# Channel attention with row normalisation and expert-choice mixture-of-experts feed-forward

A Trainium2 kernel in raw Bass, and a series of changes to it. Each change is traced through the code, then its result is given.

The kernel is one software pipeline: every engine runs `for c in range(LAST)` over images and `for t in range(NI)` over steps, and `item` picks, from a lag constant, the image and row group that a stage handles at that step. SP loads chunks into the four-slot ring `xa` and stores finished chunks out of `U`, which holds two images; TensorE, VectorE, ScalarE and GpSimd normalise rows, build the channel-attention matrix, apply it, and score the tokens for 64 experts. For each segment VectorE finds the best 8 tokens and their indices, to which ScalarE adds the segment's offset on the way into `CD`, and the `pick` matmuls bring the candidates together in `MB`. After the last image the space of `U` is handed out again by `place` to views for the gather, pooling and expert stages. Semaphores order the engines, among them one per stage in `S` and `R_`, one per DMA slot, and `s_tail` and `s_prep` for the hand-over of `U`.

## The inputs

The reference program's inputs, by name, type and shape:

~~~text
x: float32 [16, 128, 128, 128]
L0_conv_wq: float32 [128, 128]
L0_conv_bq: float32 [128]
L0_conv_wk: float32 [128, 128]
L0_conv_bk: float32 [128]
L0_conv_wv: float32 [128, 128]
L0_conv_bv: float32 [128]
L0_conv_wo: float32 [128, 128]
L0_conv_bo: float32 [128]
L0_conv_gamma: float32 [128]
L0_conv_beta: float32 [128]
L0_ffn_gate_w: float32 [64, 128]
L0_ffn_gate_b: float32 [64]
L0_ffn_weight1: float32 [64, 129, 512]
L0_ffn_weight2: float32 [64, 513, 128]
~~~

## The kernel

This version passes the check below. Parts that the changes do not touch are left out, as marked.

~~~python
from contextlib import ExitStack
import concourse.bass as bass
from concourse import mybir
F32 = mybir.dt.float32
U32 = mybir.dt.uint32
ALU = mybir.AluOpType
ACT = mybir.ActivationFunctionType
AX = mybir.AxisListType.X
P = 128
W = 128
TI = 4
NI = P // TI
IC = 4
NK = NI // IC
TC = TI * IC
CW = TC * W
IW = TI * W
XR = 4
NO = 3
HEADS = 8
E = 64
K = 8
EPS_C, EPS_O, EPS_T = 1e-6, 1e-5, 1e-5
SI = 8
NS = NI // SI
SW = SI * TI // 2 * P
HID = 512
HC = HID // P
L_LOAD, L_BNA, L_RA, L_NMU, L_U, L_TRU, L_UT, L_GRAM = 0, 6, 10, 11, 12, 14, 15, 16
S_G, S_A1, S_ATT, S_WP, S_MT = 48, 50, 51, 53, 54
L_MY, L_BNO, L_RO, L_Y, L_BETA, L_ACC = 55, 56, 57, 59, 60, 64
L_BNZ, L_STORE, L_RZ, L_ZN = 67, 67, 71, 72
L_TRZ, L_ZT, L_LOG, L_LTE = 73, 74, 75, 76
L_MAX, L_MAXI, L_EXP = 85, 87, 88
S_CROSS, S_TOP, S_TEXP, S_FIN = 113, 114, 115, 116
S_GATH, S_POOL, STEP = 71, 73, 1
def program(nc, x, wq, bq, wk, bk, wv, wo, gamma, beta, gate_w, gate_b, w1, w2, out):
    NB = x.shape[0]
    HW = x.shape[2] * x.shape[3]
    SCALE = float(HW) ** -0.5
    LAST = NB + 3
# ... lines 42 to 45 left out
    with ExitStack() as ctx:
        def sb(name, shape, dt=F32):
            return ctx.enter_context(nc.sbuf_tensor(name, shape, dt))
        def bank(name):
            return ctx.enter_context(nc.psum_tensor(name, [P, 512], F32))
        def sem(name):
            return ctx.enter_context(nc.semaphore(name))
        U = sb("U", [P, 2, NK, CW])
        xa = sb("xa", [P, XR, CW])
        UT = sb("UT", [P, 2, IW])
        zT = sb("zT", [P, 3, IW])
        zn = sb("zn", [P, 2, IW])
        LTS = sb("LTS", [P, 2, SW])
        ident = sb("ident", [P, P])
        pick = sb("pick", [P, 2, P])
        gam = sb("gam", [P, W])
        bet = sb("bet", [P, W])
        mask = sb("mask", [P, P])
        wvn = sb("wvn", [P, P])
        wT = sb("wT", [P, 3, P])
        bqr = sb("bqr", [1, P])
        hbk = sb("hbk", [1, P])
        gwn = LTS[0:E, 0, 0:2 * W].rearrange("p (n w) -> p n w", n=2)
        nat = LTS[:, 1, 0:3 * P].rearrange("p (n f) -> p n f", n=3)
        gws = sb("gws", [E, 2])
        gwT = sb("gwT", [P, E])
        gb2 = sb("gb2", [P, 1])
        stA = sb("stA", [P, 2, TC, 3])
        sA = sb("sA", [P, TC]); rA = sb("rA", [P, 2, TC]); nA = sb("nA", [P, 2, TC])
        eps = sb("eps", [P, 3])
        Gs = sb("Gs", [P, P]); A1s = sb("A1s", [P, P])
        At, WPs = Gs, A1s
        mx = sb("mx", [P, 3])
        MT = sb("MT", [P, 2, P])
        stO = sb("stO", [P, 2, 2 * TI, 3])
        sO = sb("sO", [P, 2 * TI]); rO = sb("rO", [P, 2, 2 * TI])
        stZ = sb("stZ", [P, 2, TC, 3])
        sZ = sb("sZ", [P, TC]); rZ = sb("rZ", [P, 2, TC])
        CD = sb("CD", [P, 2, 2 * NS * K + NS])
        CI = sb("CI", [P, 2, NS * K], U32)
        NM = sb("NM", [P, 2, NS])
        soff = sb("soff", [P, NS * K])
        XV = sb("XV", [P, 2, NS * K]); XS = sb("XS", [P, 2, NS])
        tv = sb("tv", [P, K]); tp = sb("tp", [P, K], U32); tpf = sb("tpf", [P, K]); ng = sb("ng", [P, 1])
        pos = sb("pos", [P, 2 * NS * K])
        hot = sb("hot", [P, K, 2 * NS * K])
        tok8 = sb("tok8", [P, K]); e8 = sb("e8", [P, K]); eL = sb("eL", [P, 2, NS])
        sm = sb("sm", [P, 2 + 2 * NS])
        top8 = sb("top8", [P, K])
        TV = sb("TV", [P, NB * 4])
        TK = sb("TK", [P, NB * 4])
        halves = [U[:, h, :, :].rearrange("p k n -> p (k n)") for h in range(2)]
        used = [0, 0]
        def place(h, *dims, dt=F32, parts=P):
            n = 1
            for d in dims:
                n *= d
            assert used[h] + n <= NK * CW, (h, used)
            v = halves[h][0:parts, used[h]:used[h] + n]
            used[h] += n
            if dt is not F32:
                v = v.bitcast(dt)
            if len(dims) == 2:
                return v.rearrange("p (a b) -> p a b", a=dims[0])
            if len(dims) == 3:
                return v.rearrange("p (a b c) -> p a b c", a=dims[0], b=dims[1])
            return v
        EQ = place(0, NB, 4, P)
        D = place(0, 2, 4, P)
        first = place(0, 2, 4, P)
        before = place(0, P)
        fold = place(0, E)
        FW = place(0, 2, 4, E)
        allone = place(0, P)
        wvb = place(0, 2, 4); nfirst = place(0, 2, 4)
        idx = place(0, NB, 4, dt=U32)
        idxs = place(0, NB, 4, dt=U32)
        cu = place(0, 5, NB * 4, dt=U32); tokf = place(0, NB * 4)
        rowf = place(0, NB, 4); boff = place(0, NB)
        stR = place(0, 2, 4, 3); vR = place(0, 2, 4); sR = place(0, 2, 4); rR = place(0, 2, 4)
        PT = place(0, E, NB)
        b1s = place(1, HID, parts=E); b2s = place(1, W, parts=E)
        b1T = place(1, HC, E); b2T = place(1, E)
        HB = place(1, 2, HC * NB); HT = place(1, 2, HC * NB)
        OT = place(1, NB, 2, E)
        V = place(1, 2, 4, W)
        CS = 4
        C = place(1, CS, 4, W)
        WR = 8
        wring = place(1, WR, 2 * HID)
        R = xa[:, :, :].rearrange("p a (b j w) -> p (a b) j w", j=4, w=W)
# ... lines 137 to 139 left out
        O = [bank(f"O{i}") for i in range(NO)]
# ... lines 141 to 149 left out
        S = {n: sem("s_" + n) for n in names}
# ... lines 151 to 155 left out
        R_ = {n: sem("r_" + n) for n in tnames}
        def val(b):
            c, it = b
            return c if it is None else it * 2 + c
        def cnt(b, per, extra):
            c, it = b
            base = c * per + extra
            return base if it is None else it * (2 * per) + base
        def item(b, t, lag, per=1):
            c, it = b
            off, i = divmod(t - lag, NI)
            if it is None and not 0 <= c + off < NB:
                return None
            return ((c + off, it), i // per) if i % per == 0 else None
        def pair_of(b, t, lag):
            r = item(b, t, lag)
            return (r[0], r[1] // 2) if r and r[1] % 2 == 1 else None
        def late(b, t, start):
            c, it = b
            n, rest = divmod((c - NB) * NI + t - start, STEP)
            return n if it is None and rest == 0 and 0 <= n < NB else None
        def wait(eng, s, value):
            if not (isinstance(value, int) and value <= 0):
                eng.wait_ge(s, value)
        def dma_uses(b, extra=0):
            c, it = b
            base = 16 * (c // 2 + 1 + extra)
            return base if it is None else it * 16 + base
        def bodies(eng, body):
            for c in range(LAST):
                body((c, None))
        def chunk(b, k):
            return U[:, b[0] % 2, k, :]
        def utile(b, i, j):
            o = (i % IC) * IW + j * W
            return U[:, b[0] % 2, i // IC, o:o + W]
        def pair(ap, n):
            return ap[:, 2 * n * W:(2 * n + 2) * W].rearrange("p (h w) -> p w h", h=2)
        NCONST = 16 * 11
        block = ctx.enter_context(nc.Block())
        @block.sync
        def _(sp):
            for i, w in enumerate((wq, wk, wo)):
                sp.dma_start(nat[:, i, :], w).then_inc(s_const, 16)
            sp.dma_start(wvn[:, :], wv).then_inc(s_const, 16)
            sp.dma_start(bqr[:, :], bq.rearrange("(a n) -> a n", a=1)).then_inc(s_const, 16)
            sp.dma_start(hbk[:, :], bk.rearrange("(a n) -> a n", a=1)).then_inc(s_const, 16)
            sp.dma_start(gam[:, :], gamma.rearrange("(a n) -> a n", a=1).to_broadcast([P, W])).then_inc(s_const, 16)
            sp.dma_start(bet[:, :], beta.rearrange("(a n) -> a n", a=1).to_broadcast([P, W])).then_inc(s_const, 16)
            sp.dma_start(gwn[:, 0, :], gate_w).then_inc(s_const, 16)
            for g in range(2):
                sp.dma_start(gb2[g * E:(g + 1) * E, :], gate_b.rearrange("(e a) -> e a", a=1)).then_inc(s_const, 16)
            def body(b):
                for t in range(NI):
                    if r := item(b, t, L_LOAD, IC):
                        a, k = r
                        wait(sp, S["u_ready"], cnt(a, NI, IC * (k - XR + 1)))
                        bv = val(a)
                        sp.dma_start(xa[:, k % XR:k % XR + 1, :],
                                     x_v[:, bass.ds(bv, 1), k * CW:(k + 1) * CW]).then_inc(s_x[k % XR], 16)
                    if r := item(b, t, L_STORE, IC):
                        a, k = r
                        n = a[0] % 2 * NK + k
                        wait(sp, s_acc[n], dma_uses(a))
                        bv = val(a)
                        sp.dma_start(out_v[:, bass.ds(bv, 1), k * CW:(k + 1) * CW],
                                     U[:, a[0] % 2, k:k + 1, :]).then_inc(s_store[n], 16)
            bodies(sp, body)
            sp.wait_ge(S["zn"], NB * NI)
            for n in range(2 * NK):
                sp.wait_ge(s_store[n], 16 * (NB // 2))
            sp.sem_inc(s_tail, 1)
            sp.dma_start(b1s, w1[:, W, :]).then_inc(s_bias, 16)
            sp.dma_start(b2s, w2[:, HID, :]).then_inc(s_bias, 16)
            def weights(e, n, s, first):
                if not first:
                    sp.wait_ge(R_["o"], n - WR + 1)
                sp.dma_start(wring[:, s:s + 1, 0:HID], w1v[0:W, bass.ds(e, 1), :]).then_inc(s_w[s], 16)
                sp.dma_start(wring[:, s, HID:2 * HID].rearrange("p (a c o) -> p a c o", a=1, c=HC),
                             w2v[:, bass.ds(e, 1), :, :]).then_inc(s_w[s], 16)
# ... lines 236 to 240 left out
            for q in range(CS):
                sp.wait_ge(s_sc[q], 64 * (NB // CS))
        @block.gpsimd
        def _(pool):
# ... lines 245 to 251 left out
            gp.affine_select(out=ident[:, :], in_=ident[:, :], compare_op=ALU.not_equal, fill=1.0, base=0,
                             pattern=[[-1, P]], channel_multiplier=1).then_inc(s_iota, 1)
            hd = P // HEADS
            mv = mask[:, :].rearrange("p (h d) -> p h d", d=hd)
            gp.affine_select(out=mv, in_=mv, compare_op=ALU.is_ge, fill=-1e30, base=0,
                             pattern=[[-hd, HEADS], [0, hd]], channel_multiplier=1).then_inc(s_iota, 1)
            for g in range(2):
                pv = pick[:, g, :].rearrange("p (r e) -> p r e", r=2)
                gp.affine_select(out=pv, in_=pv, compare_op=ALU.not_equal, fill=1.0, base=-g * E,
                                 pattern=[[0, 2], [-1, E]], channel_multiplier=1).then_inc(s_iota, 1)
            pool.wait_ge(s_iota, 7)
            gp.affine_select(out=mv, in_=mv, compare_op=ALU.is_ge, fill=-1e30, base=hd - 1,
                             pattern=[[hd, HEADS], [0, hd]], channel_multiplier=-1).then_inc(s_iota, 1)
            for g in range(2):
                pool.wait_ge(s_iota, 8 + g)
                gp.iota(soff[g * E:(g + 1) * E, :].rearrange("p (s k) -> p s k", k=K),
                        pattern=[[SW, NS], [0, K]], base=g * NS * SW, channel_multiplier=0,
                        allow_small_or_imprecise_dtypes=True).then_inc(s_iota, 1)
            pool.wait_ge(s_iota, 10)
            gp.iota(pos[:, :], pattern=[[1, 2 * NS * K]], base=0, channel_multiplier=0,
                    allow_small_or_imprecise_dtypes=True).then_inc(s_iota, 1)
            pool.wait_ge(s_const, NCONST)
            bet_b = bet[:, :].unsqueeze(1).to_broadcast([P, TI, W])
            def rows(a, i):
                o = i % IC * IW
                return chunk(a, i // IC)[:, o:o + IW].rearrange("p (h w) -> p h w", w=W)
            def gather(n):
                if n == 0:
                    pool.wait_ge(s_tail, 1)
                    gp.memset(before, 1.0).then_inc(s_prep, 1)
                    gp.memset(allone, 1.0).then_inc(s_prep, 1)
                    gp.iota(boff, pattern=[[HW, NB]], base=0, channel_multiplier=0,
                            allow_small_or_imprecise_dtypes=True).then_inc(s_prep, 1)
                    pool.wait_ge(s_prep, 3)
                    gp.affine_select(out=before, in_=before, compare_op=ALU.is_gt, fill=0.0,
                                     base=0, pattern=[[-1, P]], channel_multiplier=1).then_inc(s_prep, 1)
                pool.wait_ge(R_["idx"], n + 1)
                wait(pool, R_["rbn"], n - 3)
# ... lines 290 to 293 left out
            def body(b):
                for t in range(NI):
                    if r := item(b, t, L_NMU, IC):
                        a, k = r
                        pool.wait_ge(S["a_rstd"], cnt(a, NK, k + 1))
                        wait(pool, S["u_ready"], cnt(a, NI, IC * (k - 1)))
                        gp.tensor_tensor(nA[:, k % 2, :], stA[:, k % 2, :, 1], rA[:, k % 2, :], ALU.mult).then_inc(S["a_nmu"], 1)
                        pool.wait_ge(S["a_nmu"], cnt(a, 2 * NK, 2 * k + 1))
                        gp.tensor_scalar(nA[:, k % 2, :], nA[:, k % 2, :], -1.0, None, ALU.mult).then_inc(S["a_nmu"], 1)
# ... lines 303 to 345 left out
        def _(act):
# ... lines 347 to 349 left out
            def body(b):
                for t in range(NI):
# ... lines 352 to 370 left out
                    if r := pair_of(b, t, L_RO):
# ... lines 372 to 375 left out
                        wait(act, S["y"], cnt(a, NI, 2 * p - 2))
                        sc.activation(rO[:, p % 2, :], sO[:, :], ACT.Exp, scale=-0.5).then_inc(S["o_r"], 1)
                    if r := item(b, t, L_RA, IC):
                        a, k = r
                        act.wait_ge(S["a_bn"], cnt(a, NI, IC * k + IC))
                        sc.activation(sA[:, :], stA[:, k % 2, :, 2], ACT.Ln, scale=1.0 / W, bias=eps[:, 0:1]).then_inc(S["a_ln"], 1)
                        act.wait_ge(S["a_ln"], cnt(a, NK, k + 1))
                        wait(act, S["a_nmu"], cnt(a, 2 * NK, 2 * (k - 1)))
                        sc.activation(rA[:, k % 2, :], sA[:, :], ACT.Exp, scale=-0.5).then_inc(S["a_rstd"], 1)
                    if r := item(b, t, L_U):
                        a, i = r
# ... lines 387 to 395 left out
                    if r := item(b, t, L_RZ, IC):
                        a, k = r
                        act.wait_ge(S["z_bn"], cnt(a, NI, IC * k + IC))
                        sc.activation(sZ[:, :], stZ[:, k % 2, :, 2], ACT.Ln, scale=1.0 / W, bias=eps[:, 2:3]).then_inc(S["z_ln"], 1)
                        act.wait_ge(S["z_ln"], cnt(a, NK, k + 1))
                        wait(act, S["zn"], cnt(a, NI, IC * (k - 1)))
                        sc.activation(rZ[:, k % 2, :], sZ[:, :], ACT.Exp, scale=-0.5).then_inc(S["z_r"], 1)
                    if r := item(b, t, L_EXP, SI):
                        a, s = r
                        act.wait_ge(S["seg_nm"], cnt(a, NS, s + 1))
                        sc.activation(LTS[:, s % 2, :], LTS[:, s % 2, :], ACT.Exp, bias=NM[:, a[0] % 2, s:s + 1],
                                      accum_out=CD[:, a[0] % 2, 2 * NS * K + s:2 * NS * K + s + 1]).then_inc(S["seg_exp"], 1)
                        act.wait_ge(S["seg_i"], cnt(a, NS, s + 1))
                        q = a[0] % 2
                        sc.activation(CD[:, q, (NS + s) * K:(NS + s + 1) * K], CI[:, q, s * K:(s + 1) * K], ACT.Identity,
                                      bias=soff[:, s * K:s * K + 1]).then_inc(S["cand"], 1)
                    if (r := item(b, t, S_ATT, NI)):
                        a, _ = r
                        act.wait_ge(S["nmx"], cnt(a, 1, 1))
                        sc.activation(At[:, :], At[:, :], ACT.Exp, bias=mx[:, 0:1],
                                      accum_out=mx[:, 1:2]).then_inc(S["pexp"], 1)
                    if (r := item(b, t, S_ATT + 1, NI)):
                        a, _ = r
                        act.wait_ge(S["prs"], cnt(a, 1, 1))
                        sc.activation(At[:, :], At[:, :], ACT.Identity, scale=mx[:, 2:3]).then_inc(S["p_ready"], 1)
                    if (r := item(b, t, S_TEXP, NI)):
                        a, _ = r
                        act.wait_ge(S["t1"], cnt(a, 1, 1))
                        sc.activation(e8[:, :], tv[:, :], ACT.Exp, bias=ng[:, 0:1])
                        sc.activation(eL[:, :, :], XV[:, :, 0:NS * K:K], ACT.Exp, bias=ng[:, 0:1]).then_inc(S["texp"], 1)
                    if (r := item(b, t, S_FIN, NI)):
                        a, _ = r
# ... lines 428 to 433 left out
                    if (n := late(b, t, S_POOL)) is not None:
                        act.wait_ge(R_["rvar"], n + 1)
                        sc.activation(sR[:, n % 2, :], vR[:, n % 2, :], ACT.Ln).then_inc(R_["rln"], 1)
                        act.wait_ge(R_["rln"], n + 1)
                        sc.activation(rR[:, n % 2, :], sR[:, n % 2, :], ACT.Exp, scale=-0.5).then_inc(R_["rr"], 1)
                    if (n := late(b, t, S_POOL + 1)) is not None:
                        act.wait_ge(R_["pmm"], n + 1)
                        sc.activation(PT[:, :, n:n + 1], O[n % 2][:, 0:E].unsqueeze(2), ACT.Copy).then_inc(R_["p_done"], 1)
            bodies(act, body)
            with act.Fori(0, E // 2) as g:
# ... lines 444 to 452 left out
        def _(pe):
# ... lines 454 to 462 left out
            def product(a, i):
                if i == 0:
                    pe.wait_ge(S["mt_ready"], cnt(a, 1, 1))
                wait(pe, S["scaled"], cnt(a, NI, i - NO + 1 if i >= NO else (-1, 0, -2)[i]))
                o = i % IC * IW
                te.matmul(O[i % NO][:, :], MT[:, a[0] % 2, :], chunk(a, i // IC)[:, o:o + IW],
                          start=True, stop=True).then_inc(S["my"], 1)
            def body(b):
                for t in range(NI):
# ... lines 472 to 503 left out
                    if (r := item(b, t, S_CROSS, NI)):
                        a, _ = r
                        pe.wait_ge(S["cand"], cnt(a, NS, NS))
                        pe.wait_ge(S["seg_exp"], cnt(a, NS, NS))
                        c, it = a
                        pe.wait_ge(S["mt_ready"], cnt(a, 1, 2 if it is not None else min(2, NB - c)))
                        n = 2 * NS * K + NS
                        for g in range(2):
                            last = te.matmul(MB[:, g * n:(g + 1) * n], pick[:, g, :], CD[:, a[0] % 2, :], start=True, stop=True)
                        last.then_inc(S["cross"], 1)
                    if (r := item(b, t, S_A1, NI)):
                        a, _ = r
                        pe.wait_ge(S["g_copied"], cnt(a, 1, 1))
                        wait(pe, S["crossed"], cnt(a, 1, -1))
                        wait(pe, S["mt_ready"], cnt(a, 1, 0))
                        te.matmul(MB[:, 0:P], Gs[:, :], wT[:, 1, :], start=True, stop=True).then_inc(S["a1"], 1)
                    if (r := item(b, t, S_ATT, NI)):
                        a, _ = r
                        pe.wait_ge(S["a1s"], cnt(a, 1, 1))
                        te.matmul(MB[:, 0:P], wT[:, 0, :], A1s[:, :], start=True, stop=False)
                        te.matmul(MB[:, 0:P], bqr[:, :], hbk[:, :], start=False, stop=True).then_inc(S["att"], 1)
                    if (r := item(b, t, S_WP, NI)):
                        a, _ = r
                        pe.wait_ge(S["p_ready"], cnt(a, 1, 1))
                        te.matmul(MB[:, 0:P], At[:, :], wT[:, 2, :], start=True, stop=True).then_inc(S["wp"], 1)
                    if (r := item(b, t, S_MT, NI)):
                        a, _ = r
                        pe.wait_ge(S["wps"], cnt(a, 1, 1))
                        te.matmul(MB[:, 0:P], wvn[:, :], WPs[:, :], start=True, stop=True).then_inc(S["mt"], 1)
                    if (n := late(b, t, S_POOL)) is not None:
                        pe.wait_ge(R_["diag"], n + 1)
                        wait(pe, R_["eq"], n - 1)
                        te.matmul((G, O[2])[n % 2][:, :], allone, D[:, n % 2, :, :].rearrange("p j w -> p (j w)"),
                                  start=True, stop=True).then_inc(R_["row"], 1)
                    if (n := late(b, t, S_POOL + 1)) is not None:
                        pe.wait_ge(R_["fw"], n + 1)
# ... lines 540 to 546 left out
            for c in range(HC):
                te.transpose(G[:, c * E:(c + 1) * E], b1s[:, c * P:(c + 1) * P], ident[0:E, 0:E])
            te.transpose(G[:, HC * E:(HC + 1) * E], b2s, ident[0:E, 0:E]).then_inc(R_["bt"], 1)
            pe.wait_ge(R_["btc"], 1)
            pe.wait_ge(R_["p_done"], NB)
            def hidden(n, s, uses):
                pe.wait_ge(s_w[s], uses)
                for c in range(HC):
                    last = te.matmul((G, O[2])[s % 2][:, c * NB:(c + 1) * NB], wring[:, s, c * P:(c + 1) * P],
                                     PT[:, bass.ds(n, 1), :], start=True, stop=True)
                last.then_inc(R_["h"], 1)
            def output(n, s):
                pe.wait_ge(R_["ht"], n + 1)
                wait(pe, R_["ot"], n - 1)
                for c in range(HC):
                    last = te.matmul((T0, T1)[s % 2][:, 0:NB], wring[:, s, HID + c * P:HID + (c + 1) * P],
                                     HT[:, s % 2, c * NB:(c + 1) * NB], start=(c == 0), stop=(c == HC - 1))
                last.then_inc(R_["o"], 1)
# ... lines 565 to 574 left out
            def turn(n):
                te.transpose((T0, T1)[n % 2][:, 0:P], OT[:, n, :, :].rearrange("p g e -> p (g e)"), ident[:, :]).then_inc(R_["xt"], 1)
            turn(0)
            for n in range(NB):
# ... lines 579 to 583 left out
                for j in range(4):
                    last = te.matmul(O[n % 2][:, j * P:(j + 1) * P], EQ[:, n, j, :], V[:, n % 2, j, :], start=True, stop=True)
                last.then_inc(R_["cmm"], 1)
        @block.vector
        def _(dve):
            ve = nc.vector
            dve.wait_ge(s_const, NCONST)
            chain = [0]
            def link(ins):
                chain[0] += 1
                ins.then_inc(s_setup_dve, 1)
                dve.wait_ge(s_setup_dve, chain[0])
            link(ve.tensor_scalar(hbk[:, :], hbk[:, :], float(HW), None, ALU.mult))
            link(ve.tensor_reduce(gws[:, 0:1], gwn[:, 0, :], AX, ALU.add))
            link(ve.tensor_scalar(gws[:, 1:2], gws[:, 0:1], 1.0 / W, None, ALU.mult))
            ve.tensor_scalar(gwn[:, 1, :], gwn[:, 0, :], gws[:, 1:2], None, ALU.subtract).then_inc(s_setup, 1)
            dve.wait_ge(s_wtp, 1)
            ve.tensor_copy(wT[:, :, :], T0[:, 0:3 * P].rearrange("p (n f) -> p n f", n=3)).then_inc(s_wtc, 1)
            dve.wait_ge(s_wtp, 2)
            ve.tensor_copy(gwT[:, :], MB[:, 0:E]).then_inc(s_wtc, 1)
            dve.wait_ge(s_iota, 11)
            def body(b):
                for t in range(NI):
                    if (r := item(b, t, S_G, NI)):
                        a, _ = r
                        dve.wait_ge(S["gram"], cnt(a, NI, NI))
                        ve.tensor_copy(Gs[:, :], G[:, 0:P]).then_inc(S["g_copied"], 1)
                    if r := item(b, t, L_BNO):
# ... lines 612 to 619 left out
                        ve.tensor_tensor(chunk(a, i // IC)[:, o:o + IW].rearrange("p (h w) -> p h w", w=W),
                                         O[i % NO][:, :].rearrange("p (h w) -> p h w", w=W),
                                         gam[:, :].unsqueeze(1).to_broadcast([P, TI, W]), ALU.mult).then_inc(S["scaled"], 1)
                    if (r := item(b, t, S_TOP, NI)):
                        a, _ = r
                        dve.wait_ge(S["cross"], cnt(a, 1, 1))
                        n = 2 * NS * K + NS
                        mv = MB[:, 0:2 * n].rearrange("p (g n) -> p g n", g=2)
                        ve.tensor_copy(XV[:, :, :], mv[:, :, 0:NS * K]).then_inc(S["xv"], 1)
                        ve.tensor_copy(XS[:, :, :], mv[:, :, 2 * NS * K:n])
                        xv = XV[:, :, :].rearrange("p g n -> p (g n)")
                        dve.wait_ge(S["xv"], cnt(a, 1, 1))
                        dve.sem_inc(S["tick"], 1)
                        ve.max(tv[:, :], xv).then_inc(S["t0"], 1)
                        dve.wait_ge(S["t0"], cnt(a, 3, 1))
                        ve.tensor_scalar(ng[:, :], tv[:, 0:1], -1.0, None, ALU.mult).then_inc(S["t1"], 1)
                        dve.sem_inc(S["tick"], 1)
                        ve.max_index(tp[:, :], tv[:, :], xv).then_inc(S["t0"], 1)
                        dve.wait_ge(S["t0"], cnt(a, 3, 2))
                        ve.tensor_copy(tpf[:, :], tp[:, :]).then_inc(S["t0"], 1)
                        dve.wait_ge(S["t0"], cnt(a, 3, 3))
                        xt = mv[:, :, NS * K:2 * NS * K]
                        for k in range(K):
                            last = ve.scalar_tensor_tensor(hot[:, k, :].rearrange("p (g n) -> p g n", g=2),
                                                           pos[:, :].rearrange("p (g n) -> p g n", g=2), tpf[:, k:k + 1], xt,
                                                           ALU.is_equal, ALU.mult, accum_out=tok8[:, k:k + 1])
                        last.then_inc(S["crossed"], 1)
                    if (r := item(b, t, S_A1, NI)):
                        a, _ = r
                        dve.wait_ge(S["a1"], cnt(a, 1, 1))
                        ve.tensor_copy(A1s[:, :], MB[:, 0:P]).then_inc(S["a1s"], 1)
                    if (r := item(b, t, S_ATT, NI)):
                        a, _ = r
                        dve.wait_ge(S["att"], cnt(a, 1, 1))
                        ve.scalar_tensor_tensor(At[:, :], MB[:, 0:P], SCALE, mask[:, :], ALU.mult, ALU.add).then_inc(S["att_s"], 1)
                        dve.wait_ge(S["att_s"], cnt(a, 1, 1))
                        ve.tensor_reduce(mx[:, 0:1], At[:, :], AX, ALU.max, negate=True).then_inc(S["nmx"], 1)
                    if (r := item(b, t, S_ATT + 1, NI)):
                        a, _ = r
                        dve.wait_ge(S["pexp"], cnt(a, 1, 1))
                        ve.reciprocal(mx[:, 2:3], mx[:, 1:2]).then_inc(S["prs"], 1)
                    if (r := item(b, t, S_WP, NI)):
                        a, _ = r
                        dve.wait_ge(S["wp"], cnt(a, 1, 1))
                        ve.tensor_copy(WPs[:, :], MB[:, 0:P]).then_inc(S["wps"], 1)
                    if (r := item(b, t, S_MT, NI)):
                        a, _ = r
                        dve.wait_ge(S["mt"], cnt(a, 1, 1))
                        ve.tensor_copy(MT[:, a[0] % 2, :], MB[:, 0:P]).then_inc(S["mt_ready"], 1)
                    if r := item(b, t, L_BNA):
                        a, i = r
# ... lines 671 to 690 left out
                    if r := item(b, t, L_MAX, SI):
                        a, s = r
                        q = a[0] % 2
                        dve.wait_ge(S["lt_done"], cnt(a, NI // 2, (SI * s + SI) // 2))
                        if s == 0:
                            wait(dve, S["cross"], cnt(a, 1, -1))
                        dve.sem_inc(S["tick"], 1)
                        ve.max(CD[:, q, s * K:(s + 1) * K], LTS[:, s % 2, :]).then_inc(S["seg_v"], 1)
                    if (r := item(b, t, L_MAXI, SI)):
                        a, s = r
                        q = a[0] % 2
                        dve.wait_ge(S["seg_v"], cnt(a, NS, s + 1))
                        dve.sem_inc(S["tick"], 1)
                        ve.max_index(CI[:, q, s * K:(s + 1) * K], CD[:, q, s * K:(s + 1) * K], LTS[:, s % 2, :]).then_inc(S["seg_i"], 1)
                        ve.tensor_scalar(NM[:, q, s:s + 1], CD[:, q, s * K:s * K + 1], -1.0, None, ALU.mult).then_inc(S["seg_nm"], 1)
                    if (r := item(b, t, S_FIN, NI)):
                        a, _ = r
                        dve.wait_ge(S["texp"], cnt(a, 1, 1))
                        ve.tensor_tensor(sm[:, 2:2 + 2 * NS], eL[:, :, :].rearrange("p g n -> p (g n)"),
                                         XS[:, :, :].rearrange("p g n -> p (g n)"), ALU.mult).then_inc(S["t2"], 1)
                        dve.wait_ge(S["t2"], cnt(a, 2, 1))
                        ve.tensor_reduce(sm[:, 0:1], sm[:, 2:2 + 2 * NS], AX, ALU.add).then_inc(S["t2"], 1)
                        dve.wait_ge(S["t2"], cnt(a, 2, 2))
                        ve.reciprocal(sm[:, 1:2], sm[:, 0:1]).then_inc(S["rsum"], 1)
                        bv = val(a)
                        for g in range(2):
                            h = slice(g * E, (g + 1) * E)
                            last = ve.tensor_copy(TK[h, bass.ds(bv * 4, 4)], tok8[h, g * 4:g * 4 + 4])
                        last.then_inc(S["tk"], 1)
                    if (n := late(b, t, S_GATH)) is not None:
                        if n == 0:
                            dve.wait_ge(s_prep, 4)
                            ve.tensor_tensor(fold, ident[:, 0:E], ident[:, E:2 * E], ALU.add)
                        if n == 0:
                            dve.wait_ge(s_tail, 1)
                        if n in (0, NB - 1):
                            m = NB - 1 if n == 0 else NB
                            dve.wait_ge(S["tk"], m)
                            f = slice(4 * n, 4 * m)
                            base = 0 if n == 0 else 4
                            ve.tensor_copy(cu[:, 0, f], TK[:, f]).then_inc(R_["code"], 1)
                            dve.wait_ge(R_["code"], base + 1)
                            ve.tensor_scalar(cu[:, 1, f], cu[:, 0, f], P - 1, 7, ALU.bitwise_and, ALU.logical_shift_left)
                            ve.tensor_scalar(cu[:, 2, f], cu[:, 0, f], 6, 15 * 8, ALU.logical_shift_right, ALU.bitwise_and)
                            ve.tensor_scalar(cu[:, 3, f], cu[:, 0, f], 11, 4, ALU.logical_shift_right, ALU.bitwise_and)
                            ve.tensor_scalar(cu[:, 4, f], cu[:, 0, f], 7, 3, ALU.logical_shift_right, ALU.bitwise_and).then_inc(R_["code"], 1)
                            dve.wait_ge(R_["code"], base + 2)
                            ve.tensor_tensor(cu[:, 1, f], cu[:, 1, f], cu[:, 2, f], ALU.add)
                            ve.tensor_tensor(cu[:, 3, f], cu[:, 3, f], cu[:, 4, f], ALU.add).then_inc(R_["code"], 1)
                            dve.wait_ge(R_["code"], base + 3)
                            ve.tensor_tensor(tokf[:, f], cu[:, 1, f], cu[:, 3, f], ALU.add).then_inc(R_["code"], 1)
                            dve.wait_ge(R_["code"], base + 4)
                        ve.tensor_scalar(rowf[:, n, :], tokf[:, n * 4:n * 4 + 4], boff[:, n:n + 1], None, ALU.add).then_inc(R_["rowf"], 1)
                        dve.wait_ge(R_["rowf"], n + 1)
                        ve.tensor_copy(idx[:, n, :], rowf[:, n, :]).then_inc(R_["idx"], 1)
                    if (n := late(b, t, S_POOL)) is not None:
                        q = n % 2
                        ve.tensor_tensor(D[:, q, :, :], ident[:, :].unsqueeze(1).to_broadcast([P, 4, P]),
                                         TK[:, n * 4:n * 4 + 4].unsqueeze(2).to_broadcast([P, 4, P]), ALU.mult).then_inc(R_["diag"], 1)
                        dve.wait_ge(s_rows[n % 4], n // 4 * 64 + 64)
                        for m in range(2):
# ... lines 752 to 754 left out
                        dve.wait_ge(R_["rbn"], n + 1)
                        ve.tensor_scalar(vR[:, q, :], stR[:, q, :, 2], 1.0 / W, EPS_T, ALU.mult, ALU.add).then_inc(R_["rvar"], 1)
                        ve.tensor_tensor(R[:, n, :, :], R[:, n, :, :], stR[:, q, :, 1].unsqueeze(2).to_broadcast([P, 4, W]),
                                         ALU.subtract).then_inc(R_["cen"], 1)
# ... lines 759 to 784 left out
            def hidden(n, s):
                dve.wait_ge(R_["h"], n + 1)
                ve.tensor_tensor(HB[:, s % 2, :].rearrange("p (c b) -> p c b", b=NB),
                                 (G, O[2])[s % 2][:, 0:HC * NB].rearrange("p (c b) -> p c b", b=NB),
                                 b1T[:, :, bass.ds(n, 1)].to_broadcast([P, HC, NB]), ALU.add).then_inc(R_["hb"], 1)
            def output(n, s):
                dve.wait_ge(R_["o"], n + 1)
                ve.tensor_tensor(OT[:, :, :, bass.ds(n, 1)],
                                 (T0, T1)[s % 2][:, 0:NB].unsqueeze(2).unsqueeze(3).to_broadcast([P, NB, 2, 1]),
                                 b2T[:, bass.ds(n, 1)].unsqueeze(2).unsqueeze(3).to_broadcast([P, NB, 2, 1]), ALU.add).then_inc(R_["ot"], 1)
# ... lines 795 to 807 left out
_INS = ["x", "L0_conv_wq", "L0_conv_bq", "L0_conv_wk", "L0_conv_bk", "L0_conv_wv", "L0_conv_wo", "L0_conv_gamma",
        "L0_conv_beta", "L0_ffn_gate_w", "L0_ffn_gate_b", "L0_ffn_weight1", "L0_ffn_weight2"]
def kernel(**inputs):
# ... lines 811 to 815 left out
    for name in _INS:
        a = np.ascontiguousarray(inputs[name])
        arrays[f"in_{name}"] = a
        args.append(nc.dram_tensor(f"in_{name}", a.shape, F32, kind="ExternalInput").ap())
    shape = inputs["x"].shape
    args.append(nc.dram_tensor("out_dram", shape, F32, kind="ExternalOutput").ap())
# ... lines 822 to 825 left out
~~~

## The check

Each version is built for the chip and then run in the instruction-level simulator with its race detector on. The run must end, and the outputs must be finite and agree with the reference within bounds. A version can fail by a data race (a PSUM bank conflict among them), a semaphore race, a deadlock, NaN or inf, wrong values, a read of memory that it has not written, or a refusal by the build. The simulator fills memory that was never written with NaN and refuses most reads of bytes that still belong to an earlier tile.

## Change 1, to the kernel above

~~~diff
--- before.py
+++ after.py
@@ -63,7 +63,7 @@
         mask = sb("mask", [P, P])
         wvn = sb("wvn", [P, P])
         wT = sb("wT", [P, 3, P])
-        bqr = sb("bqr", [1, P])
+        bqk = sb("bqk", [1, 2, P])
         hbk = sb("hbk", [1, P])
         gwn = LTS[0:E, 0, 0:2 * W].rearrange("p (n w) -> p n w", n=2)
         nat = LTS[:, 1, 0:3 * P].rearrange("p (n f) -> p n f", n=3)
@@ -88,7 +88,7 @@
         XV = sb("XV", [P, 2, NS * K]); XS = sb("XS", [P, 2, NS])
         tv = sb("tv", [P, K]); tp = sb("tp", [P, K], U32); tpf = sb("tpf", [P, K]); ng = sb("ng", [P, 1])
         pos = sb("pos", [P, 2 * NS * K])
-        hot = sb("hot", [P, K, 2 * NS * K])
+        hot = sb("hot", [P, 2 * NS * K])
         tok8 = sb("tok8", [P, K]); e8 = sb("e8", [P, K]); eL = sb("eL", [P, 2, NS])
         sm = sb("sm", [P, 2 + 2 * NS])
         top8 = sb("top8", [P, K])
@@ -198,8 +198,8 @@
             for i, w in enumerate((wq, wk, wo)):
                 sp.dma_start(nat[:, i, :], w).then_inc(s_const, 16)
             sp.dma_start(wvn[:, :], wv).then_inc(s_const, 16)
-            sp.dma_start(bqr[:, :], bq.rearrange("(a n) -> a n", a=1)).then_inc(s_const, 16)
-            sp.dma_start(hbk[:, :], bk.rearrange("(a n) -> a n", a=1)).then_inc(s_const, 16)
+            sp.dma_start(bqk[:, 0, :], bq.rearrange("(a n) -> a n", a=1)).then_inc(s_const, 16)
+            sp.dma_start(bqk[:, 1, :], bk.rearrange("(a n) -> a n", a=1)).then_inc(s_const, 16)
             sp.dma_start(gam[:, :], gamma.rearrange("(a n) -> a n", a=1).to_broadcast([P, W])).then_inc(s_const, 16)
             sp.dma_start(bet[:, :], beta.rearrange("(a n) -> a n", a=1).to_broadcast([P, W])).then_inc(s_const, 16)
             sp.dma_start(gwn[:, 0, :], gate_w).then_inc(s_const, 16)
@@ -521,7 +521,7 @@
                         a, _ = r
                         pe.wait_ge(S["a1s"], cnt(a, 1, 1))
                         te.matmul(MB[:, 0:P], wT[:, 0, :], A1s[:, :], start=True, stop=False)
-                        te.matmul(MB[:, 0:P], bqr[:, :], hbk[:, :], start=False, stop=True).then_inc(S["att"], 1)
+                        te.matmul(MB[:, 0:P], bqk[:, 0, :], hbk[:, :], start=False, stop=True).then_inc(S["att"], 1)
                     if (r := item(b, t, S_WP, NI)):
                         a, _ = r
                         pe.wait_ge(S["p_ready"], cnt(a, 1, 1))
@@ -593,7 +593,7 @@
                 chain[0] += 1
                 ins.then_inc(s_setup_dve, 1)
                 dve.wait_ge(s_setup_dve, chain[0])
-            link(ve.tensor_scalar(hbk[:, :], hbk[:, :], float(HW), None, ALU.mult))
+            link(ve.tensor_scalar(hbk[:, :], bqk[:, 1, :], float(HW), None, ALU.mult))
             link(ve.tensor_reduce(gws[:, 0:1], gwn[:, 0, :], AX, ALU.add))
             link(ve.tensor_scalar(gws[:, 1:2], gws[:, 0:1], 1.0 / W, None, ALU.mult))
             ve.tensor_scalar(gwn[:, 1, :], gwn[:, 0, :], gws[:, 1:2], None, ALU.subtract).then_inc(s_setup, 1)
@@ -640,7 +640,7 @@
                         dve.wait_ge(S["t0"], cnt(a, 3, 3))
                         xt = mv[:, :, NS * K:2 * NS * K]
                         for k in range(K):
-                            last = ve.scalar_tensor_tensor(hot[:, k, :].rearrange("p (g n) -> p g n", g=2),
+                            last = ve.scalar_tensor_tensor(hot[:, :].rearrange("p (g n) -> p g n", g=2),
                                                            pos[:, :].rearrange("p (g n) -> p g n", g=2), tpf[:, k:k + 1], xt,
                                                            ALU.is_equal, ALU.mult, accum_out=tok8[:, k:k + 1])
                         last.then_inc(S["crossed"], 1)
~~~

The change loads bq and bk into one tensor `bqk`, makes `hbk` only the scaled copy of bk, and shrinks `hot` to one row that all `K` passes write. Two things are to be checked: whether the `K` overlapping writes of `hot` are harmless with no wait between them, and whether every reader of the bias rows finds its data in `bqk` or `hbk`.

`hot` now has shape `[P, 2 * NS * K]`, which is 64 fp32 per partition with `NS` at 4. The loop `for k in range(K)` issues 8 `scalar_tensor_tensor` instructions on VectorE, and each writes all 64 columns of `hot`. The wait in front of the loop is `dve.wait_ge(S["t0"], cnt(a, 3, 3))`; inside the loop nothing increments or awaits a semaphore, and only the eighth pass raises `S["crossed"]`. Pass `k = 1` therefore writes the bytes of pass `k = 0` with nothing to show that pass 0 has completed. The Trainium skill, "VectorE: DVE Perf Modes", calls the flush between two VectorE instructions no data-visibility fence. The wanted sums go to separate columns of `tok8`, and no printed line reads `hot`; the detector's rule is broken all the same.

The bias rows hold. VectorE waits for `NCONST`, 11 DMAs at 16, before it scales `bqk[:, 1, :]` into `hbk`, and `link` waits for that write. PE reads both rows behind `S["a1s"]`, raised later in VectorE's stream. The unordered writes of `hot` remain a data race.

Verdict: it fails with a data race.

Result: the version failed with a data race.

~~~text
RaceCondition: Single-core race (core 0)
WRITE(hot) without proper synchronization with prior op WRITE(hot) which is DVE instruction #527, but this WRITE is only synchronized with DVE instructions through #526.
Prior Instruction I-28810 : DVE TensorScalarPtr wait:S[s_t0]>=3 out=[dt.float32@hot_set:[[64, 128], [1, 64]], dt.float32@tok8_set:[[8, 128], [1, 1]]] in=[dt.float32@pos_set:[[64, 128], [1, 64]], dt.float32@tpf_set:[[8, 128], [1, 1]], dt.float32@MB_set+32:[[512, 128], [68, 2], [1, 32]]] op0=AluOpType.is_equal reverse0=False op1=AluOpType.mult reverse1=False apply_transpose=False is_tensor_scalar_addr=False is_scalar_tensor_tensor=True is_tensor_tensor_scan=False negate_second_output=False 
[cut]
~~~

## Change 2, to the kernel above

~~~diff
--- before.py
+++ after.py
@@ -63,7 +63,7 @@
         mask = sb("mask", [P, P])
         wvn = sb("wvn", [P, P])
         wT = sb("wT", [P, 3, P])
-        bqr = sb("bqr", [1, P])
+        bqk = sb("bqk", [1, 2, P])
         hbk = sb("hbk", [1, P])
         gwn = LTS[0:E, 0, 0:2 * W].rearrange("p (n w) -> p n w", n=2)
         nat = LTS[:, 1, 0:3 * P].rearrange("p (n f) -> p n f", n=3)
@@ -84,6 +84,7 @@
         CD = sb("CD", [P, 2, 2 * NS * K + NS])
         CI = sb("CI", [P, 2, NS * K], U32)
         NM = sb("NM", [P, 2, NS])
+        cu = sb("cu", [P, 5, NB * 4], U32)
         soff = sb("soff", [P, NS * K])
         XV = sb("XV", [P, 2, NS * K]); XS = sb("XS", [P, 2, NS])
         tv = sb("tv", [P, K]); tp = sb("tp", [P, K], U32); tpf = sb("tpf", [P, K]); ng = sb("ng", [P, 1])
@@ -93,7 +94,7 @@
         sm = sb("sm", [P, 2 + 2 * NS])
         top8 = sb("top8", [P, K])
         TV = sb("TV", [P, NB * 4])
-        TK = sb("TK", [P, NB * 4])
+        TK = sb("TK", [P, NB * 4]); tokf = sb("tokf", [P, NB * 4])
         halves = [U[:, h, :, :].rearrange("p k n -> p (k n)") for h in range(2)]
         used = [0, 0]
         def place(h, *dims, dt=F32, parts=P):
@@ -120,7 +121,6 @@
         wvb = place(0, 2, 4); nfirst = place(0, 2, 4)
         idx = place(0, NB, 4, dt=U32)
         idxs = place(0, NB, 4, dt=U32)
-        cu = place(0, 5, NB * 4, dt=U32); tokf = place(0, NB * 4)
         rowf = place(0, NB, 4); boff = place(0, NB)
         stR = place(0, 2, 4, 3); vR = place(0, 2, 4); sR = place(0, 2, 4); rR = place(0, 2, 4)
         PT = place(0, E, NB)
@@ -198,8 +198,8 @@
             for i, w in enumerate((wq, wk, wo)):
                 sp.dma_start(nat[:, i, :], w).then_inc(s_const, 16)
             sp.dma_start(wvn[:, :], wv).then_inc(s_const, 16)
-            sp.dma_start(bqr[:, :], bq.rearrange("(a n) -> a n", a=1)).then_inc(s_const, 16)
-            sp.dma_start(hbk[:, :], bk.rearrange("(a n) -> a n", a=1)).then_inc(s_const, 16)
+            sp.dma_start(bqk[:, 0, :], bq.rearrange("(a n) -> a n", a=1)).then_inc(s_const, 16)
+            sp.dma_start(bqk[:, 1, :], bk.rearrange("(a n) -> a n", a=1)).then_inc(s_const, 16)
             sp.dma_start(gam[:, :], gamma.rearrange("(a n) -> a n", a=1).to_broadcast([P, W])).then_inc(s_const, 16)
             sp.dma_start(bet[:, :], beta.rearrange("(a n) -> a n", a=1).to_broadcast([P, W])).then_inc(s_const, 16)
             sp.dma_start(gwn[:, 0, :], gate_w).then_inc(s_const, 16)
@@ -521,7 +521,7 @@
                         a, _ = r
                         pe.wait_ge(S["a1s"], cnt(a, 1, 1))
                         te.matmul(MB[:, 0:P], wT[:, 0, :], A1s[:, :], start=True, stop=False)
-                        te.matmul(MB[:, 0:P], bqr[:, :], hbk[:, :], start=False, stop=True).then_inc(S["att"], 1)
+                        te.matmul(MB[:, 0:P], bqk[:, 0, :], hbk[:, :], start=False, stop=True).then_inc(S["att"], 1)
                     if (r := item(b, t, S_WP, NI)):
                         a, _ = r
                         pe.wait_ge(S["p_ready"], cnt(a, 1, 1))
@@ -593,7 +593,7 @@
                 chain[0] += 1
                 ins.then_inc(s_setup_dve, 1)
                 dve.wait_ge(s_setup_dve, chain[0])
-            link(ve.tensor_scalar(hbk[:, :], hbk[:, :], float(HW), None, ALU.mult))
+            link(ve.tensor_scalar(hbk[:, :], bqk[:, 1, :], float(HW), None, ALU.mult))
             link(ve.tensor_reduce(gws[:, 0:1], gwn[:, 0, :], AX, ALU.add))
             link(ve.tensor_scalar(gws[:, 1:2], gws[:, 0:1], 1.0 / W, None, ALU.mult))
             ve.tensor_scalar(gwn[:, 1, :], gwn[:, 0, :], gws[:, 1:2], None, ALU.subtract).then_inc(s_setup, 1)
@@ -721,8 +721,6 @@
                         if n == 0:
                             dve.wait_ge(s_prep, 4)
                             ve.tensor_tensor(fold, ident[:, 0:E], ident[:, E:2 * E], ALU.add)
-                        if n == 0:
-                            dve.wait_ge(s_tail, 1)
                         if n in (0, NB - 1):
                             m = NB - 1 if n == 0 else NB
                             dve.wait_ge(S["tk"], m)
~~~

The change loads both biases into `bqk`, gives `cu` and `tokf` their own SBUF tensors instead of space in `U`, and drops VectorE's wait on `s_tail`. Two things are to be checked: whether `s_prep` at 4 orders VectorE's writes of `fold`, `rowf` and `idx` after the last use of `U`, and whether `hbk` is filled from `bqk` before its matmul.

In `gather(0)` GpSimd runs `pool.wait_ge(s_tail, 1)` and only then issues four instructions that each raise `s_prep`: two memsets, the `iota` into `boff` and, behind `pool.wait_ge(s_prep, 3)`, the `affine_select` on `before`. SP raises `s_tail` after `S["zn"]` has reached `NB * NI` and after each of the 16 semaphores `s_store[n]` has reached `16 * (NB // 2)`, one full 16 per store. A count of 4 on `s_prep` therefore follows every store out of `U` and every `zn` step, which is all that the dropped wait ensured. VectorE waits for that 4 in front of the write of `fold`, and `rowf` and `idx` come later in the same stream, so all three are ordered. `cu` and `tokf` no longer lie in `U`.

The bk row lands in `bqk[:, 1, :]`, one of 11 DMAs counted by `NCONST` = 176. VectorE waits for 176, scales the row into `hbk`, and `link` waits for that write. PE's bias matmul stands behind `S["a1s"]`, raised by a VectorE copy further down that stream. `hbk` is full before it is read.

Verdict: it passes the check.

Result: the version passed the check.

## Change 3, on top of change 2

~~~diff
--- before.py
+++ after.py
@@ -84,7 +84,6 @@
         CD = sb("CD", [P, 2, 2 * NS * K + NS])
         CI = sb("CI", [P, 2, NS * K], U32)
         NM = sb("NM", [P, 2, NS])
-        cu = sb("cu", [P, 5, NB * 4], U32)
         soff = sb("soff", [P, NS * K])
         XV = sb("XV", [P, 2, NS * K]); XS = sb("XS", [P, 2, NS])
         tv = sb("tv", [P, K]); tp = sb("tp", [P, K], U32); tpf = sb("tpf", [P, K]); ng = sb("ng", [P, 1])
@@ -94,7 +93,7 @@
         sm = sb("sm", [P, 2 + 2 * NS])
         top8 = sb("top8", [P, K])
         TV = sb("TV", [P, NB * 4])
-        TK = sb("TK", [P, NB * 4]); tokf = sb("tokf", [P, NB * 4])
+        TK = sb("TK", [P, NB * 4])
         halves = [U[:, h, :, :].rearrange("p k n -> p (k n)") for h in range(2)]
         used = [0, 0]
         def place(h, *dims, dt=F32, parts=P):
@@ -121,6 +120,7 @@
         wvb = place(0, 2, 4); nfirst = place(0, 2, 4)
         idx = place(0, NB, 4, dt=U32)
         idxs = place(0, NB, 4, dt=U32)
+        cu = place(0, 5, NB * 4, dt=U32); tokf = place(0, NB * 4)
         rowf = place(0, NB, 4); boff = place(0, NB)
         stR = place(0, 2, 4, 3); vR = place(0, 2, 4); sR = place(0, 2, 4); rR = place(0, 2, 4)
         PT = place(0, E, NB)
@@ -721,6 +721,8 @@
                         if n == 0:
                             dve.wait_ge(s_prep, 4)
                             ve.tensor_tensor(fold, ident[:, 0:E], ident[:, E:2 * E], ALU.add)
+                        if n == 0:
+                            dve.wait_ge(s_tail, 1)
                         if n in (0, NB - 1):
                             m = NB - 1 if n == 0 else NB
                             dve.wait_ge(S["tk"], m)
~~~

The change moves `cu` and `tokf` back into half 0 of `U` through `place` and restores VectorE's wait on `s_tail`. Two things are to be checked: whether every write of `cu` and `tokf` follows the last store out of `U`, and whether half 0 holds all its placed views within the limit that `place` asserts.

VectorE's first write of `cu` sits behind `dve.wait_ge(s_prep, 4)` and `dve.wait_ge(s_tail, 1)`. SP executes `sp.sem_inc(s_tail, 1)` after waiting for `S["zn"]` to reach `NB * NI` and for each of the 16 semaphores `s_store[n]` to reach `16 * (NB // 2)`. Each store adds 16, and the Trainium skill, "DMA: Bandwidth & Descriptors", says that the full count means all data has landed. Every store out of `U` is thus finished. The other writes of `cu` and `tokf`, those at `n` = `NB - 1` included, are later in the same stream, so they follow too.

Half 0 has `NK * CW` = 8 * 2048 = 16384 elements. The views of fixed size take 2944: `D` and `first` 1024 each, `FW` 512, `before` and `allone` 128 each, `fold` 64, and 64 for the small vectors. The others take 613 per image: `EQ` 512, `PT` 64, `cu` 20, and 17 for `idx`, `idxs`, `tokf`, `rowf` and `boff`. `R` has 16 rows indexed by image, which bounds `NB` at 16. The total is 2944 + 9808 = 12752, inside the assert.

Verdict: it passes the check.

Result: the version passed the check.

## Change 4, to the kernel above

~~~diff
--- before.py
+++ after.py
@@ -721,8 +721,6 @@
                         if n == 0:
                             dve.wait_ge(s_prep, 4)
                             ve.tensor_tensor(fold, ident[:, 0:E], ident[:, E:2 * E], ALU.add)
-                        if n == 0:
-                            dve.wait_ge(s_tail, 1)
                         if n in (0, NB - 1):
                             m = NB - 1 if n == 0 else NB
                             dve.wait_ge(S["tk"], m)
~~~

The change removes VectorE's wait on `s_tail` at the first `S_GATH` step, while `cu` and `tokf` stay in `U`. Two things are to be checked: whether the wait for `s_prep` at 4 already implies that `s_tail` was incremented, and whether every later VectorE write into `U`, `cu` included, is ordered behind that wait.

VectorE still executes `dve.wait_ge(s_prep, 4)` at `n == 0`. The printed increments of `s_prep` are four GpSimd instructions in `gather(0)`: memsets of `before` and `allone`, the `iota` into `boff`, and the `affine_select` on `before` behind `pool.wait_ge(s_prep, 3)`. All four are issued after `pool.wait_ge(s_tail, 1)`. SP raises `s_tail` once `S["zn"]` is at `NB * NI` and all 16 `s_store[n]` are at `16 * (NB // 2)`. So `s_prep` at 4 implies `s_tail` at 1 and every store out of `U` complete.

`fold`, itself a view in half 0 of `U`, is the first VectorE write behind that wait. The writes of `cu`, `tokf`, `rowf` and `idx` follow it in program order, the second round of `cu` at `n` = `NB - 1` included. `D` is written from `S_POOL` = 73 on, two steps after `S_GATH` = 71. None of them can be issued until the wait on `s_prep` has let VectorE go on, so each is ordered behind the last store and the last `zn` step, and the order of `U` is kept.

Verdict: it passes the check.

Result: the version passed the check.

## Change 5, on top of change 2

~~~diff
--- before.py
+++ after.py
@@ -121,6 +121,7 @@
         wvb = place(0, 2, 4); nfirst = place(0, 2, 4)
         idx = place(0, NB, 4, dt=U32)
         idxs = place(0, NB, 4, dt=U32)
+        cu = place(0, 5, NB * 4, dt=U32); tokf = place(0, NB * 4)
         rowf = place(0, NB, 4); boff = place(0, NB)
         stR = place(0, 2, 4, 3); vR = place(0, 2, 4); sR = place(0, 2, 4); rR = place(0, 2, 4)
         PT = place(0, E, NB)
~~~

The change adds a `place` line that rebinds `cu` and `tokf` to views in half 0 of `U`, with the separate SBUF tensors still allocated. Two things are to be checked: whether VectorE's writes of `cu` and `tokf`, with no wait of its own on `s_tail`, follow the last use of `U`, and whether the placed views fit in half 0.

The new line stands after both `sb` calls, so the names `cu` and `tokf` in VectorE's code mean the views in half 0 of `U`. VectorE writes them behind `dve.wait_ge(s_prep, 4)`. The four increments come from GpSimd's two memsets, its `iota` into `boff` and its `affine_select` on `before`, all issued after `pool.wait_ge(s_tail, 1)`. SP raises `s_tail` when `S["zn"]` is at `NB * NI` and each of 16 `s_store[n]` is at `16 * (NB // 2)`. Every store out of `U` and every `zn` step is then complete, so both writes follow its last use.

Half 0 offers `NK * CW` = 16384 elements. `D` and `first` take 2048 together, `FW` 512, `before` and `allone` 256, `fold` 64 and the small vectors 64, in all 2944. Each image adds 512 for `EQ`, 64 for `PT`, 13 for `idx`, `idxs`, `rowf` and `boff`, and now 24 for `cu` and `tokf`: 613. `R` offers 16 image rows, so `NB` is at most 16, and 2944 + 16 * 613 = 12752 stays within the assert.

Verdict: it passes the check.

Result: the version passed the check.
